# Attention-times-V accumulation, head normalisation split between Vector and GpSimd, deeper probability buffering, and rescheduled attention hand-offs

A Trainium2 kernel in raw Bass, reviewed for correctness before it was run.

## The reference

~~~python
import numpy as np
import jax
import jax.numpy as jnp
def _softmax(x, axis=-1):
    return jax.nn.softmax(x, axis=axis)
def _gelu(x):
    return jax.nn.gelu(x, approximate=True)
def _silu(x):
    return jax.nn.silu(x)
def _sigmoid(x):
    return jax.nn.sigmoid(x)
def _layernorm(x, axis=-1, eps=1e-05):
    m = jnp.mean(x, axis=axis, keepdims=True)
    v = jnp.var(x, axis=axis, keepdims=True)
    return (x - m) / jnp.sqrt(v + eps)
def _scatter_add(tgt, idx, src, axis=0):
    return tgt.at[idx].add(src)
def _segment_sum(src, seg, n):
    return jax.ops.segment_sum(src, seg, n)
kernel_name = 'mk_adj_resnorm_d1_adj_r2_0924a8'
def setup_inputs(seed: int=0):
    np.random.seed(seed)
    _w = jnp.asarray
    def _rec_inputs():
        import jax
        import jax.numpy as jnp
        _gk = jax.random.key(seed)
        x = 7.22e-05 + 1 * jax.random.normal(jax.random.fold_in(_gk, 1), (64, 128, 512), jnp.float32)
        _w = (1.0 + jnp.arange(128, dtype=jnp.float32)) ** (-0.5)
        _w = _w / _w.mean()
        _pij = jnp.clip(0.125 * _w[:, None] * _w[None, :], 0.0, 1.0)
        _a = jax.random.uniform(jax.random.fold_in(_gk, 2), (64, 128, 128)) < _pij
        _a = jnp.logical_or(_a, jnp.eye(128, dtype=bool))
        adj = _a.astype(jnp.int32)
        return (x, adj)
    x, adj = _rec_inputs()
    def _L0_gnn_setup():
        import jax, jax.numpy as jnp
        import numpy as np
        import math
        D_MODEL = 512
        N_HEADS = 16
        D_HEAD = D_MODEL // N_HEADS
        B, S = (4, 1024)
        key = jax.random.key(seed)
        ks = jax.random.split(key, 10)
        x = jax.random.normal(ks[0], (B, S, D_MODEL), dtype=jnp.float32)
        mask = jax.random.randint(ks[1], (B, S, S), 0, 2, dtype=jnp.int32)
        eye = jnp.eye(S, dtype=jnp.int32)[None]
        mask = jnp.maximum(mask, eye)
        std = 1.0 / math.sqrt(D_MODEL)
        Wq = jax.random.normal(ks[2], (D_MODEL, D_MODEL), dtype=jnp.float32) * std
        Wk = jax.random.normal(ks[3], (D_MODEL, D_MODEL), dtype=jnp.float32) * std
        Wv = jax.random.normal(ks[4], (D_MODEL, D_MODEL), dtype=jnp.float32) * std
        Wo = jax.random.normal(ks[5], (D_MODEL, D_MODEL), dtype=jnp.float32) * std
        bq = jnp.zeros((D_MODEL,), dtype=jnp.float32)
        bk = jnp.zeros((D_MODEL,), dtype=jnp.float32)
        bv = jnp.zeros((D_MODEL,), dtype=jnp.float32)
        bo = jnp.zeros((D_MODEL,), dtype=jnp.float32)
        return {'x': x, 'mask': mask, 'Wq': Wq, 'bq': bq, 'Wk': Wk, 'bk': bk, 'Wv': Wv, 'bv': bv, 'Wo': Wo, 'bo': bo}
    _L0_gnn_all = _L0_gnn_setup()
    _L0_gnn_in = {k: v for k, v in _L0_gnn_all.items() if k in ('Wq', 'bq', 'Wk', 'bk', 'Wv', 'bv', 'Wo', 'bo')}
    del _L0_gnn_all
    return {'x': x, 'adj': adj, 'L0_gnn_Wq': _L0_gnn_in['Wq'], 'L0_gnn_bq': _L0_gnn_in['bq'], 'L0_gnn_Wk': _L0_gnn_in['Wk'], 'L0_gnn_bk': _L0_gnn_in['bk'], 'L0_gnn_Wv': _L0_gnn_in['Wv'], 'L0_gnn_bv': _L0_gnn_in['bv'], 'L0_gnn_Wo': _L0_gnn_in['Wo'], 'L0_gnn_bo': _L0_gnn_in['bo']}
def reference(x, adj, L0_gnn_Wq, L0_gnn_bq, L0_gnn_Wk, L0_gnn_bk, L0_gnn_Wv, L0_gnn_bv, L0_gnn_Wo, L0_gnn_bo):
    import jax
    import jax.numpy as jnp
    def _L0_gnn_ref(x, mask, Wq, bq, Wk, bk, Wv, bv, Wo, bo):
        import jax, jax.numpy as jnp
        import numpy as np
        import math
        D_MODEL = 512
        N_HEADS = 16
        D_HEAD = D_MODEL // N_HEADS
        B, S = (4, 1024)
        b, s, _ = x.shape
        scale = 1.0 / math.sqrt(D_HEAD)
        def heads(t):
            return t.reshape(b, s, N_HEADS, D_HEAD).transpose(0, 2, 1, 3)
        q = heads(x @ Wq + bq)
        k = heads(x @ Wk + bk)
        v = heads(x @ Wv + bv)
        scores = jnp.einsum('bhqd,bhkd->bhqk', q, k) * scale
        scores = jnp.where(mask[:, None] == 0, -jnp.inf, scores)
        attn = jax.nn.softmax(scores, axis=-1)
        out = jnp.einsum('bhqk,bhkd->bhqd', attn, v)
        out = out.transpose(0, 2, 1, 3).reshape(b, s, D_MODEL)
        return out @ Wo + bo
    x = _layernorm(x + _L0_gnn_ref(x, adj, L0_gnn_Wq, L0_gnn_bq, L0_gnn_Wk, L0_gnn_bk, L0_gnn_Wv, L0_gnn_bv, L0_gnn_Wo, L0_gnn_bo), axis=-1)
    return x
_drawn_inputs = setup_inputs
def setup_inputs(seed=0):
    import zlib
    import numpy as np
    out = dict(_drawn_inputs(seed))
    spreads = {'L0_gnn_bq': (0.0, 0.271),
     'L0_gnn_bk': (0.0, 0.8),
     'L0_gnn_bv': (0.0, 0.1),
     'L0_gnn_bo': (0.0, 0.1)}
    factors = {}
    for name, (base, spread) in spreads.items():
        noise = np.random.default_rng([zlib.crc32(name.encode()), seed]).standard_normal(out[name].shape)
        drawn = base * np.exp(spread * noise) if base else spread * noise
        out[name] = jnp.asarray(drawn.astype(out[name].dtype))
    for name, factor in factors.items():
        out[name] = (out[name] * factor).astype(out[name].dtype)
    return out
~~~

## The kernel before

This version passed the check below.

~~~python
import math
from contextlib import ExitStack
import concourse.bass as bass
from concourse import mybir
F32 = mybir.dt.float32
F16 = mybir.dt.float16
I32 = mybir.dt.int32
ALU = mybir.AluOpType
ACT = mybir.ActivationFunctionType
P = 128
HEADS = 16
UP = 16.0
P_UP = 1024.0
MASKED = -1e30
EPS = 1e-5
GB = 2
QUAD = 32
def build_program(nc, x_rows, x_cols, adj, w_dram, b_cols, bo, out):
    B, S, D = out.shape
    DH = D // HEADS
    KC = D // P
    HC = HEADS // KC
    NG = B // GB
    SLOTS = GB * KC
    TOK = GB * S
    HW = HC * S
    V_LO, V_HI, V_ONE = 0, DH, 2 * DH
    VC = 2 * DH + 1
    AC = DH + 1
    AS = DH + 2
    VS = 2 * DH + 2
    assert S == P and DH == QUAD and KC == 4 and GB == 2 and NG % 2 == 0 and NG >= 6
    EXP_SCALE = 1.0 / (UP * UP * math.sqrt(DH))
    LAST = NG - 1
    Q, K, V, Y = "q", "k", "v", "y"
    TASKS = ((Q, 0), (Q, 1), (K, 0), (K, 1), (V, 0), (Y, 0), (V, 1), (Y, 1))
    LAG = 3
    RANK = {(Q, 0): 0, (Q, 1): 1, (K, 0): 2, (K, 1): 3, (V, 0): 4, (V, 1): 5}
    N_SPLIT = len(RANK)
    NB = 2
    def unit(g, s):
        return g * SLOTS + s
    def split_no(g, kind, i):
        return g * N_SPLIT + RANK[kind, i]
    def bank_of(kind, i, prologue=False):
        if prologue:
            return RANK[kind, i] % NB
        return TASKS.index((kind, i)) % NB
    def y_bank_of(g, b):
        return b if isinstance(g, int) and g == LAST else bank_of(Y, b)
    def x_half_no(g, h):
        return g * 2 + h
    def batch(g, b):
        return g * GB + b
    def dma_round(g, k):
        return (g // 2 if isinstance(g, int) else k) + 1
    def turn_round(g, s):
        return 2 * g + s // NT + 1
    NT = 4
    def wait(eng, sem, value):
        if not isinstance(value, int) or value > 0:
            eng.wait_ge(sem, value)
    def at_least(g, n):
        return not isinstance(g, int) or g >= n
    def has_next(g):
        return not isinstance(g, int) or g < LAST
    def has_x_next2(g):
        return not isinstance(g, int) or g < LAST - 1
    def back(g, s, lag):
        return (g, s - lag) if s >= lag else (g - 1, s - lag + SLOTS)
    def exists(g):
        return not isinstance(g, int) or g >= 0
    def all_groups(eng, group):
        group(0, 0, 0)
        group(1, 1, 0)
        with eng.Fori(1, NG // 2 - 1) as k:
            group(2 * k, 0, k)
            group(2 * k + 1, 1, k)
        group(NG - 2, 0, NG // 2 - 1)
        group(NG - 1, 1, NG // 2 - 1)
    with ExitStack() as ctx:
        def sb(name, shape, dt):
            return ctx.enter_context(nc.sbuf_tensor(name, shape, dt))
        def ps(name, shape, dt):
            return ctx.enter_context(nc.psum_tensor(name, shape, dt))
        def sem(name):
            return ctx.enter_context(nc.semaphore(name))
        w_land = [sb(f"w_land{i}", [P, KC, D], F32) for i in range(2)]
        w_hi = {n: sb(f"w{n}_hi", [P, KC, D], F16) for n in "qkvo"}
        w_lo = {n: sb(f"w{n}_lo", [P, KC, D], F16) for n in "qkvo"}
        b_raw = sb("b_raw", [P, 3, KC], F32)
        b_qk_up = sb("b_qk_up", [P, 2, KC], F32)
        b_v_wide = sb("b_v_wide", [P, KC, P], F32)
        b_out = sb("b_out", [P, D], F32)
        minus_half = sb("minus_half", [P, 1], F32)
        masked_out = sb("masked_out", [P, 1], F32)
        x_in = [sb(f"x_in{i}", [P, GB, D], F32) for i in range(2)]
        x_res = sb("x_res", [P, 2, GB, D], F32)
        w_raw = {"q": w_land[0], "k": w_land[1], "v": x_res[:].rearrange("p i b d -> p (i b) d"), "o": w_land[0]}
        adj_in = [sb(f"adj_in{i}", [P, GB, S], I32) for i in range(2)]
        mask = [sb(f"mask{i}", [P, GB, S], F32) for i in range(2)]
        xT_raw = sb("xT_raw", [P, KC, TOK], F32)
        xT_hi = [sb(f"xT_hi{i}", [P, KC, TOK], F16) for i in range(2)]
        xT_lo = [sb(f"xT_lo{i}", [P, KC, TOK], F16) for i in range(2)]
        part = {(n, h): [sb(f"{n}T_{h}{i}", [P, KC, TOK], F16) for i in range(2)] for n in "qk" for h in ("hi", "lo")}
        v_parts = [sb(f"v_parts{i}", [P, GB, HEADS, VS], F16) for i in range(2)]
        masked = [sb(f"masked{i}", [P, HC, S], F32) for i in range(2)]
        minus_max = [sb(f"minus_max{i}", [P, HC], F32) for i in range(2)]
        probs = [sb(f"probs{i}", [P, HW], F32) for i in range(2)]
        p_pair = [sb(f"p_pair{i}", [P, 2 * HW], F16) for i in range(2)]
        pT = [sb(f"pT{i}", [P, 2 * HC, S], F16) for i in range(NT)]
        inv_sum = [sb(f"inv_sum{i}", [P, HC], F32) for i in range(2)]
        attn = [sb(f"attn{i}", [P, D], F32) for i in range(2)]
        a_pair = [sb(f"a_pair{i}", [P, 2 * D], F16) for i in range(2)]
        aT = [sb(f"aT{i}", [P, 2 * KC, S], F16) for i in range(2)]
        y = [sb(f"y{i}", [P, D], F32) for i in range(2)]
        stats = [sb(f"stats{i}", [P, 6], F32) for i in range(2)]
        moments = [sb(f"moments{i}", [P, 2], F32) for i in range(2)]
        minus_mean = [sb(f"minus_mean{i}", [P, 1], F32) for i in range(2)]
        var_eps = [sb(f"var_eps{i}", [P, 1], F32) for i in range(2)]
        inv_std = [sb(f"inv_std{i}", [P, 1], F32) for i in range(2)]
        score_ps = [ps(f"score_ps{j}", [P, HC, S], F32) for j in range(HC)]
        proj_ps = [ps(f"proj_ps{i}", [P, D], F32) for i in range(NB)]
        av_ps = [ps(f"av_ps{i}", [P, D], F32) for i in range(2)]
        b_out_ps = av_ps[1]
        av_view = [a[:, 0:HC * AS].rearrange("p (h c) -> p h c", h=HC) for a in av_ps]
        xT_loaded = sem("xT_loaded")
        x_loaded = [sem(f"x_loaded{i}") for i in range(2)]
        adj_loaded = [sem(f"adj_loaded{i}") for i in range(2)]
        w_loaded = {n: [sem(f"w{n}_loaded{c}") for c in range(KC if n == "q" else 1)] for n in "qkvo"}
        bias_loaded = sem("bias_loaded")
        bo_loaded = sem("bo_loaded")
        stored = [sem(f"stored{i}") for i in range(2)]
        p_turned = [sem(f"p_turned{i}") for i in range(NT)]
        a_turned = [sem(f"a_turned{i}") for i in range(2)]
        const_made = sem("const_made")
        ones_made = sem("ones_made")
        w_hi_made = sem("w_hi_made")
        w_lo_made = sem("w_lo_made")
        bias_made = sem("bias_made")
        b_out_mm = sem("b_out_mm")
        b_out_made = sem("b_out_made")
        split_mm = sem("split_mm")
        y_mm = sem("y_mm")
        score_done = sem("score_done")
        av_done = sem("av_done")
        x_hi_done = sem("x_hi_done")
        a_hi_done = sem("a_hi_done")
        split_hi = sem("split_hi")
        exp_done = sem("exp_done")
        p_hi_done = sem("p_hi_done")
        x_lo_done = sem("x_lo_done")
        a_lo_done = sem("a_lo_done")
        split_out = sem("split_out")
        mask_made = sem("mask_made")
        max_done = sem("max_done")
        p_lo_done = sem("p_lo_done")
        inv_done = sem("inv_done")
        norm_done = sem("norm_done")
        y_summed = sem("y_summed")
        stats_done = sem("stats_done")
        moments_done = sem("moments_done")
        res_made = sem("res_made")
        ln_small = sem("ln_small")
        ln_done = sem("ln_done")
        vector_goes = sem("vector_goes")
        gpsimd_goes = sem("gpsimd_goes")
        sync_goes = sem("sync_goes")
        def low_part_x(eng, g, h, par):
            eng.wait_ge(x_hi_done, x_half_no(g, h) + 1)
            half = slice(h * KC // 2, (h + 1) * KC // 2)
            eng.tensor_tensor(xT_lo[par][:, half], xT_raw[:, half], xT_hi[par][:, half],
                              ALU.subtract).then_inc(x_lo_done, 1)
        block = ctx.enter_context(nc.Block())
        @block.sync
        def _(sp):
            def load_x(g, par):
                sp.dma_start(x_in[par][:], x_rows[g]).then_inc(x_loaded[par], 16)
            def load_xT(g):
                sp.dma_start(xT_raw[:], x_cols[g]).then_inc(xT_loaded, 16)
            def load_adj(g, par):
                sp.dma_start(adj_in[par][:], adj[g]).then_inc(adj_loaded[par], 16)
            def load_w(n):
                for c, loaded in enumerate(w_loaded[n]):
                    rows = slice(c, c + 1) if len(w_loaded[n]) > 1 else slice(0, KC)
                    sp.dma_start(w_raw[n][:, rows], w_dram["qkvo".index(n), :, rows]).then_inc(loaded, 16)
            def turn_probs(g, s):
                u = unit(g, s)
                sp.wait_ge(p_lo_done, u + 1)
                sp.sem_inc(sync_goes, 1)
                wait(sp, av_done, u - NT + 1)
                sp.sem_inc(sync_goes, 1)
                sp.dma_start_transpose(pT[s % NT][:], p_pair[s % 2][:]).then_inc(p_turned[s % NT], 16)
            def turn_attn(g, b):
                n = batch(g, b)
                sp.wait_ge(a_lo_done, n + 1)
                sp.sem_inc(sync_goes, 1)
                wait(sp, y_mm, n - 1)
                sp.sem_inc(sync_goes, 1)
                sp.dma_start_transpose(aT[b][:], a_pair[b][:]).then_inc(a_turned[b], 16)
            def store(g, b):
                sp.wait_ge(ln_done, batch(g, b) + 1)
                sp.dma_start(out[batch(g, b)], y[b][:]).then_inc(stored[b], 16)
            def group(g, par, k):
                nxt = 1 - par
                for s in range(SLOTS):
                    before, slot = back(g, s, 1)
                    if exists(before):
                        turn_probs(before, slot)
                    if s == 0 and has_next(g):
                        if at_least(g, 1):
                            sp.wait_ge(mask_made, g)
                        load_adj(g + 1, nxt)
                    if s == 0 and has_x_next2(g):
                        sp.wait_ge(x_lo_done, x_half_no(g + 2, 0))
                        load_xT(g + 2)
                    if s == 1 and at_least(g, 1):
                        if has_next(g):
                            sp.wait_ge(res_made, batch(g, 0))
                            load_x(g + 1, nxt)
                    if s in (1, 4) and at_least(g, 1):
                        turn_attn(g - 1, s // 4)
                    if s in (0, 2) and at_least(g, 2):
                        store(g - 2, s // 2)
            load_xT(0)
            load_w("q")
            sp.dma_start(b_raw[:], b_cols[:]).then_inc(bias_loaded, 16)
            load_w("k")
            load_w("v")
            sp.wait_ge(x_lo_done, 2)
            load_xT(1)
            load_adj(0, 0)
            sp.wait_ge(w_lo_made, KC)
            load_w("o")
            sp.dma_start(b_out[:], bo.partition_broadcast(P)).then_inc(bo_loaded, 16)
            load_x(0, 0)
            load_x(1, 1)
            all_groups(sp, group)
            turn_probs(LAST, SLOTS - 1)
            store(LAST - 1, 0)
            turn_attn(LAST, 0)
            store(LAST - 1, 1)
            turn_attn(LAST, 1)
            for b in range(GB):
                store(LAST, b)
            for b in range(GB):
                sp.wait_ge(stored[b], 16 * NG)
        @block.gpsimd
        def _(pool):
            def residual(g, b, par, k):
                pool.wait_ge(x_loaded[par], 16 * dma_round(g, k))
                if at_least(g, 2):
                    pool.wait_ge(y_summed, batch(g - 2, b) + 1)
                pool.tensor_tensor(x_res[:, par, b], x_in[par][:, b], b_out[:], ALU.add).then_inc(res_made, 1)
            def normalize(g, b):
                n = batch(g, b)
                pool.wait_ge(moments_done, n + 1)
                pool.sem_inc(gpsimd_goes, 1)
                pool.tensor_scalar(minus_mean[b][:], moments[b][:, 0:1], -1.0, 0.0, ALU.mult,
                                   ALU.add).then_inc(ln_small, 1)
                pool.tensor_scalar(var_eps[b][:], moments[b][:, 1:2], 1.0, EPS, ALU.mult,
                                   ALU.add).then_inc(ln_small, 1)
                pool.wait_ge(ln_small, n * 3 + 2)
                pool.tensor_tensor(inv_std[b][:], var_eps[b][:], minus_half[:], ALU.pow).then_inc(ln_small, 1)
                pool.wait_ge(ln_small, n * 3 + 3)
                pool.sem_inc(gpsimd_goes, 1)
                pool.tensor_scalar(y[b][:], y[b][:], minus_mean[b][:], inv_std[b][:], ALU.add,
                                   ALU.mult).then_inc(ln_done, 1)
            def group(g, par, k):
                for s in range(SLOTS):
                    if s == 1 and at_least(g, 2):
                        normalize(g - 2, 1)
                    if s == 2:
                        if not at_least(g, 1):
                            pool.wait_ge(b_out_made, 1)
                        residual(g, 0, par, k)
                    if s == 4:
                        residual(g, 1, par, k)
                    if s in (3, 6) and has_x_next2(g):
                        low_part_x(pool, g + 2, (s - 3) // 3, par)
                    if s == 7 and at_least(g, 1):
                        normalize(g - 1, 0)
            pool.memset(minus_half[:], -0.5).then_inc(const_made, 1)
            pool.memset(masked_out[:], MASKED).then_inc(const_made, 1)
            pool.wait_ge(const_made, 2)
            all_groups(pool, group)
            normalize(LAST - 1, 1)
            normalize(LAST, 0)
            normalize(LAST, 1)
        @block.scalar
        def _(act):
            def high_part_x(g, h, par):
                act.wait_ge(xT_loaded, 16 * (g + 1))
                if at_least(g, 2):
                    act.wait_ge(split_mm, split_no(g - 2, V, 1) + 1)
                half = slice(h * KC // 2, (h + 1) * KC // 2)
                act.activation(xT_hi[par][:, half], xT_raw[:, half], ACT.Copy).then_inc(x_hi_done, 1)
            def high_part_attn(g, b):
                n = batch(g, b)
                act.wait_ge(norm_done, unit(g, KC * (b + 1)))
                if at_least(g, 1):
                    act.wait_ge(a_turned[b], 16 * g)
                act.activation(a_pair[b][:, 0:D], attn[b][:], ACT.Copy, scale=UP).then_inc(a_hi_done, 1)
            def high_part_bank(g, kind, i, par, prologue=False):
                act.wait_ge(split_mm, split_no(g, kind, i) + 1)
                src = proj_ps[bank_of(kind, i, prologue)]
                if kind == V:
                    if at_least(g, 2):
                        act.wait_ge(av_done, unit(g - 1, 0))
                    act.activation(v_parts[par][:, i, :, V_HI:V_HI + DH], src[:].rearrange("p (h d) -> p h d", h=HEADS),
                                   ACT.Copy).then_inc(split_hi, 1)
                    return
                if at_least(g, 2):
                    act.wait_ge(score_done, unit(g - 1, 0))
                row = 0 if kind == Q else 1
                for c in range(2):
                    m = 2 * i + c
                    ins = act.activation(part[kind, "hi"][par][:, m, :], src[:, c * TOK:(c + 1) * TOK], ACT.Identity,
                                         bias=b_qk_up[:, row, m:m + 1])
                ins.then_inc(split_hi, 1)
            def exponentials(g, s):
                u = unit(g, s)
                act.wait_ge(max_done, u + 1)
                wait(act, p_lo_done, u - 1)
                for j in range(HC):
                    ins = act.activation(probs[s % 2][:, j * S:(j + 1) * S], masked[s % 2][:, j], ACT.Exp,
                                         bias=minus_max[s % 2][:, j:j + 1], scale=-1.0)
                ins.then_inc(exp_done, 1)
            def high_part_probs(g, s):
                act.wait_ge(exp_done, unit(g, s) + 1)
                before, slot = back(g, s, 2)
                if exists(before):
                    act.wait_ge(p_turned[slot % NT], 16 * turn_round(before, slot))
                act.activation(p_pair[s % 2][:, 0:HW], probs[s % 2][:], ACT.Copy, scale=P_UP).then_inc(p_hi_done, 1)
            def group(g, par, k):
                nxt = 1 - par
                for s in range(SLOTS):
                    if s in (0, 4) and at_least(g, 1):
                        high_part_attn(g - 1, s // 4)
                    if s > 0 and TASKS[s - 1][0] != Y and has_next(g):
                        high_part_bank(g + 1, *TASKS[s - 1], nxt)
                    exponentials(g, s)
                    high_part_probs(g, s)
                    if s in (2, 5) and has_x_next2(g):
                        high_part_x(g + 2, (s - 2) // 3, par)
            for h in range(2):
                high_part_x(0, h, 0)
            act.wait_ge(ones_made, 2)
            for n in "qkvo":
                for c in range(KC):
                    if c < len(w_loaded[n]):
                        act.wait_ge(w_loaded[n][c], 16)
                    act.activation(w_hi[n][:, c], w_raw[n][:, c], ACT.Copy, scale=UP).then_inc(w_hi_made, 1)
                if n == "k":
                    act.wait_ge(bias_made, 1)
                    high_part_bank(0, Q, 0, 0, True)
                    high_part_bank(0, Q, 1, 0, True)
                if n == "v":
                    high_part_bank(0, K, 0, 0, True)
                    high_part_bank(0, K, 1, 0, True)
                    for h in range(2):
                        high_part_x(1, h, 1)
                    high_part_bank(0, V, 0, 0, True)
                    high_part_bank(0, V, 1, 0, True)
            all_groups(act, group)
            high_part_attn(LAST, 0)
            high_part_attn(LAST, 1)
        @block.vector
        def _(dve):
            def low_part_attn(g, b):
                dve.wait_ge(a_hi_done, batch(g, b) + 1)
                dve.scalar_tensor_tensor(out=a_pair[b][:, D:2 * D], in0=attn[b][:], scalar=UP, in1=a_pair[b][:, 0:D],
                                         op0=ALU.mult, op1=ALU.subtract).then_inc(a_lo_done, 1)
            def low_part_bank(g, kind, i, par, prologue=False):
                dve.wait_ge(split_hi, split_no(g, kind, i) + 1)
                src = proj_ps[bank_of(kind, i, prologue)]
                if kind == V:
                    dve.tensor_tensor(v_parts[par][:, i, :, V_LO:V_LO + DH],
                                      src[:].rearrange("p (h d) -> p h d", h=HEADS),
                                      v_parts[par][:, i, :, V_HI:V_HI + DH], ALU.subtract).then_inc(split_out, 1)
                    return
                row = 0 if kind == Q else 1
                for c in range(2):
                    m = 2 * i + c
                    ins = dve.scalar_tensor_tensor(out=part[kind, "lo"][par][:, m, :], in0=src[:, c * TOK:(c + 1) * TOK],
                                                   scalar=b_qk_up[:, row, m:m + 1], in1=part[kind, "hi"][par][:, m, :],
                                                   op0=ALU.add, op1=ALU.subtract)
                ins.then_inc(split_out, 1)
            def low_part_probs(g, s):
                dve.wait_ge(p_hi_done, unit(g, s) + 1)
                dve.scalar_tensor_tensor(out=p_pair[s % 2][:, HW:2 * HW], in0=probs[s % 2][:], scalar=P_UP,
                                         in1=p_pair[s % 2][:, 0:HW], op0=ALU.mult,
                                         op1=ALU.subtract).then_inc(p_lo_done, 1)
            def masked_max(g, s, par):
                u = unit(g, s)
                dve.wait_ge(score_done, u + 1)
                wait(dve, exp_done, u - 1)
                if s == 0:
                    dve.wait_ge(mask_made, g + 1)
                dve.sem_inc(vector_goes, 1)
                for j in range(HC):
                    ins = dve.tensor_tensor_reduce(masked[s % 2][:, j], score_ps[j][:, s % HC], mask[par][:, s // KC],
                                                   -EXP_SCALE, 3.0e38, ALU.add, ALU.min,
                                                   minus_max[s % 2][:, j:j + 1])
                ins.then_inc(max_done, 1)
            def head_norm(g, s):
                u = unit(g, s)
                b, c = s // KC, s % KC
                dve.wait_ge(av_done, u + 1)
                dve.reciprocal(inv_sum[s % 2][:], av_view[s % 2][:, :, DH]).then_inc(inv_done, 1)
                dve.wait_ge(inv_done, u + 1)
                if c == 0 and at_least(g, 1):
                    dve.wait_ge(a_lo_done, batch(g - 1, b) + 1)
                dve.tensor_tensor(attn[b][:, c * P:(c + 1) * P].rearrange("p (h d) -> p h d", h=HC),
                                  av_view[s % 2][:, :, 0:DH],
                                  inv_sum[s % 2][:].unsqueeze(2).to_broadcast([P, HC, DH]),
                                  ALU.mult).then_inc(norm_done, 1)
            def y_and_moments(g, b, par):
                n = batch(g, b)
                dve.wait_ge(y_mm, n + 1)
                dve.wait_ge(res_made, n + 1)
                if at_least(g, 1):
                    dve.wait_ge(stored[b], 16 * g)
                dve.scalar_tensor_tensor(out=y[b][:], in0=proj_ps[y_bank_of(g, b)][:], scalar=1.0 / (UP * UP),
                                         in1=x_res[:, par, b], op0=ALU.mult, op1=ALU.add).then_inc(y_summed, 1)
                dve.wait_ge(y_summed, n + 1)
                dve.bn_stats(stats[b][:], y[b][:]).then_inc(stats_done, 1)
                dve.wait_ge(stats_done, n + 1)
                if at_least(g, 1):
                    dve.wait_ge(ln_done, batch(g - 1, b) + 1)
                dve.sem_inc(vector_goes, 1)
                dve.bn_aggr(moments[b][:], stats[b][:]).then_inc(moments_done, 1)
            def make_mask(g, par, k):
                dve.wait_ge(adj_loaded[par], 16 * dma_round(g, k))
                if at_least(g, 2):
                    dve.wait_ge(max_done, unit(g - 1, 0))
                dve.scalar_tensor_tensor(out=mask[par][:].rearrange("p b t -> p (b t)"),
                                         in0=adj_in[par][:].rearrange("p b t -> p (b t)"), scalar=0.0,
                                         in1=masked_out[:].to_broadcast([P, TOK]), op0=ALU.is_equal,
                                         op1=ALU.mult).then_inc(mask_made, 1)
            def group(g, par, k):
                nxt = 1 - par
                for s in range(SLOTS):
                    masked_max(g, s, par)
                    before, slot = back(g, s, 1)
                    if exists(before):
                        low_part_probs(before, slot)
                    if s in (1, 4) and at_least(g, 1):
                        low_part_attn(g - 1, s // 4)
                    if s > 0 and TASKS[s - 1][0] != Y and has_next(g):
                        low_part_bank(g + 1, *TASKS[s - 1], nxt)
                    before, slot = back(g, s, LAG + 1)
                    if exists(before):
                        head_norm(before, slot)
                    if s == 0 and at_least(g, 2):
                        y_and_moments(g - 2, 1, par)
                    if s == 6 and at_least(g, 1):
                        y_and_moments(g - 1, 0, nxt)
                    if s == 1 and not at_least(g, 1):
                        dve.wait_ge(b_out_mm, 1)
                        dve.wait_ge(bo_loaded, 16)
                        dve.tensor_tensor(b_out[:], b_out_ps[:], b_out[:], ALU.add).then_inc(b_out_made, 1)
                    if s == 7 and has_next(g):
                        make_mask(g + 1, nxt, k + par)
            for i in range(2):
                dve.memset(v_parts[i][:, :, :, V_ONE:VC], UP).then_inc(ones_made, 1)
            for h in range(2):
                low_part_x(dve, 0, h, 0)
            for i, n in enumerate("qkvo"):
                if n == "o":
                    dve.wait_ge(const_made, 2)
                    make_mask(0, 0, 0)
                for c in range(KC):
                    dve.wait_ge(w_hi_made, i * KC + c + 1)
                    dve.scalar_tensor_tensor(out=w_lo[n][:, c], in0=w_raw[n][:, c], scalar=UP, in1=w_hi[n][:, c],
                                             op0=ALU.mult, op1=ALU.subtract).then_inc(w_lo_made, 1)
                if n == "q":
                    dve.wait_ge(bias_loaded, 16)
                    dve.tensor_scalar(b_qk_up[:], b_raw[:, 0:2], UP, None, ALU.mult).then_inc(bias_made, 1)
                    dve.tensor_copy(b_v_wide[:], b_raw[:, 2].unsqueeze(2).to_broadcast([P, KC, P])).then_inc(bias_made, 1)
                if n == "k":
                    dve.wait_ge(bias_made, 1)
                    low_part_bank(0, Q, 0, 0, True)
                    low_part_bank(0, Q, 1, 0, True)
                if n == "v":
                    low_part_bank(0, K, 0, 0, True)
                    low_part_bank(0, K, 1, 0, True)
                    for h in range(2):
                        low_part_x(dve, 1, h, 1)
                    low_part_bank(0, V, 0, 0, True)
                    low_part_bank(0, V, 1, 0, True)
            all_groups(dve, group)
            low_part_probs(LAST, SLOTS - 1)
            head_norm(LAST, SLOTS - 4)
            low_part_attn(LAST, 0)
            y_and_moments(LAST - 1, 1, 1 - LAST % 2)
            head_norm(LAST, SLOTS - 3)
            head_norm(LAST, SLOTS - 2)
            head_norm(LAST, SLOTS - 1)
            low_part_attn(LAST, 1)
            y_and_moments(LAST, 0, LAST % 2)
            y_and_moments(LAST, 1, LAST % 2)
        @block.tensor
        def _(pe):
            def mm(dst, lhsT, rhs, first, last):
                return pe.matmul(dst, lhsT, rhs, start=first, stop=last)
            def weight_made(kind, ki):
                pe.wait_ge(w_lo_made, "qkvo".index(kind) * KC + ki + 1)
            def qk_bank(kind, half, dst, par, fresh):
                for c in range(2):
                    cols = slice((2 * half + c) * P, (2 * half + c + 1) * P)
                    o = dst[:, c * TOK:(c + 1) * TOK]
                    for ki in range(KC):
                        if fresh and c == 0:
                            weight_made(kind, ki)
                        hi, lo = w_hi[kind][:, ki, cols], w_lo[kind][:, ki, cols]
                        mm(o, hi, xT_hi[par][:, ki], ki == 0, False)
                        mm(o, hi, xT_lo[par][:, ki], False, False)
                        ins = mm(o, lo, xT_hi[par][:, ki], False, ki == KC - 1)
                return ins
            def v_bank(b, dst, par, fresh):
                toks = slice(b * S, (b + 1) * S)
                for ki in range(KC):
                    if fresh:
                        weight_made(V, ki)
                    mm(dst[:], xT_hi[par][:, ki, toks], w_hi[V][:, ki], ki == 0, False)
                    mm(dst[:], xT_hi[par][:, ki, toks], w_lo[V][:, ki], False, False)
                    ins = mm(dst[:], xT_lo[par][:, ki, toks], w_hi[V][:, ki], False, ki == KC - 1)
                return ins
            def split_bank(g, kind, i, par, fresh=False, prologue=False):
                dst = proj_ps[bank_of(kind, i, prologue)]
                if kind == V:
                    ins = v_bank(i, dst, par, fresh)
                else:
                    ins = qk_bank(kind, i, dst, par, fresh)
                ins.then_inc(split_mm, 1)
            def y_bank(g, b):
                pe.wait_ge(a_turned[b], 16 * (g + 1))
                dst = proj_ps[y_bank_of(g, b)]
                for ki in range(KC):
                    if not at_least(g, 1):
                        weight_made("o", ki)
                    mm(dst[:], aT[b][:, ki], w_hi["o"][:, ki], ki == 0, False)
                    mm(dst[:], aT[b][:, ki], w_lo["o"][:, ki], False, False)
                    ins = mm(dst[:], aT[b][:, KC + ki], w_hi["o"][:, ki], False, ki == KC - 1)
                ins.then_inc(y_mm, 1)
            def step_bank(g, s, par):
                kind, i = TASKS[s]
                nxt = 1 - par
                if kind == Y:
                    if not at_least(g, 1):
                        return
                    if i == 1:
                        pe.wait_ge(y_summed, batch(g - 1, 0) + 1)
                    elif has_next(g):
                        pe.wait_ge(split_out, split_no(g + 1, K, 1) + 1)
                    else:
                        pe.wait_ge(y_summed, batch(g - 2, 1) + 1)
                    y_bank(g - 1, i)
                    return
                if not has_next(g):
                    return
                if s == 0:
                    pe.wait_ge(x_lo_done, x_half_no(g + 2, 0))
                if s >= 2:
                    pe.wait_ge(split_out, split_no(g + 1, *TASKS[s - 2]) + 1)
                elif not at_least(g, 1):
                    pe.wait_ge(split_out, split_no(g, V, s) + 1)
                elif s == 0:
                    pe.wait_ge(split_out, split_no(g, V, 1) + 1)
                elif at_least(g, 2):
                    pe.wait_ge(y_summed, batch(g - 2, 1) + 1)
                else:
                    pe.wait_ge(split_out, split_no(g, K, 1) + 1)
                split_bank(g + 1, kind, i, nxt)
            def scores(g, s, par):
                u = unit(g, s)
                b, c = s // KC, s % KC
                if s == 0:
                    pe.wait_ge(split_out, split_no(g, K, 1) + 1)
                wait(pe, max_done, u)
                toks = slice(b * S, (b + 1) * S)
                for n, (qh, kh) in enumerate((("hi", "hi"), ("hi", "lo"), ("lo", "hi"), ("lo", "lo"))):
                    for j in range(HC):
                        rows = slice(QUAD * j, QUAD * (j + 1))
                        ins = mm(score_ps[j][:, s % HC], part[Q, qh][par][rows, c, toks], part[K, kh][par][rows, c, toks],
                                 n == 0, n == 3)
                ins.then_inc(score_done, 1)
            def attend(g, s, par):
                u = unit(g, s)
                b, c = s // KC, s % KC
                pe.wait_ge(p_turned[s % NT], 16 * turn_round(g, s))
                wait(pe, norm_done, u - 1)
                if c == 0:
                    pe.wait_ge(split_out, split_no(g, V, b) + 1)
                if isinstance(g, int) and u == 1:
                    pe.wait_ge(b_out_made, 1)
                for j in range(HC):
                    h = HC * c + j
                    o = av_view[s % 2][:, j, 0:AC]
                    mm(o, pT[s % NT][:, j], v_parts[par][:, b, h, V_HI:VC], True, False)
                    mm(o, pT[s % NT][:, HC + j], v_parts[par][:, b, h, V_HI:VC], False, False)
                    ins = mm(o[:, 0:DH], pT[s % NT][:, j], v_parts[par][:, b, h, V_LO:V_LO + DH], False, True)
                ins.then_inc(av_done, 1)
            def group(g, par, k):
                nxt = 1 - par
                for s in range(SLOTS):
                    step_bank(g, s, par)
                    before, slot = back(g, s, LAG)
                    if not has_next(g) and s < SLOTS - 1:
                        scores(g, s + 1, par)
                    if exists(before):
                        attend(before, slot, par if s >= LAG else nxt)
                    if has_next(g):
                        if s < SLOTS - 1:
                            scores(g, s + 1, par)
                        else:
                            scores(g + 1, 0, nxt)
            pe.wait_ge(x_lo_done, 2)
            for kind, i in RANK:
                if kind != Q:
                    pe.wait_ge(split_out, split_no(0, kind, i) - 1)
                split_bank(0, kind, i, 0, fresh=i == 0, prologue=True)
            pe.wait_ge(w_loaded["o"][0], 16)
            pe.wait_ge(bias_made, 2)
            for ki in range(KC):
                ins = mm(b_out_ps[:], b_v_wide[:, ki], w_raw["o"][:, ki], ki == 0, ki == KC - 1)
            ins.then_inc(b_out_mm, 1)
            scores(0, 0, 0)
            all_groups(pe, group)
            attend(LAST, SLOTS - 3, LAST % 2)
            attend(LAST, SLOTS - 2, LAST % 2)
            y_bank(LAST, 0)
            attend(LAST, SLOTS - 1, LAST % 2)
            pe.wait_ge(y_summed, batch(LAST - 1, 1) + 1)
            y_bank(LAST, 1)
def layouts(x, adj, weights, biases, bo):
    import numpy as np
    B, S, D = x.shape
    KC = D // P
    return {
        "x_rows": x.reshape(B // GB, GB, S, D).transpose(0, 2, 1, 3),
        "x_cols": x.reshape(B // GB, GB * S, KC, P).transpose(0, 3, 2, 1),
        "adj": adj.reshape(B // GB, GB, S, S).transpose(0, 2, 1, 3),
        "weights": np.stack([w.reshape(KC, P, D).transpose(1, 0, 2) for w in weights]),
        "biases": np.stack([b.reshape(KC, P).T for b in biases], axis=1),
        "bo": bo,
    }
def kernel(x, adj, L0_gnn_Wq, L0_gnn_bq, L0_gnn_Wk, L0_gnn_bk, L0_gnn_Wv, L0_gnn_bv, L0_gnn_Wo, L0_gnn_bo):
    import numpy as np
    import concourse.bacc as bacc
    from concourse.bass_utils import run_bass_kernel_spmd
    nc = bacc.Bacc("TRN2", target_bir_lowering=False, num_devices=1)
    x, adj, bo = np.asarray(x), np.asarray(adj), np.asarray(L0_gnn_bo)
    weights = [np.asarray(w) for w in (L0_gnn_Wq, L0_gnn_Wk, L0_gnn_Wv, L0_gnn_Wo)]
    biases = [np.asarray(b) for b in (L0_gnn_bq, L0_gnn_bk, L0_gnn_bv)]
    arrays = {n: np.ascontiguousarray(a) for n, a in layouts(x, adj, weights, biases, bo).items()}
    args = [nc.dram_tensor(n, a.shape, mybir.dt.from_np(a.dtype), kind="ExternalInput").ap()
            for n, a in arrays.items()]
    out = nc.dram_tensor("out", x.shape, F32, kind="ExternalOutput").ap()
    build_program(nc, *args, out)
    return run_bass_kernel_spmd(nc, [arrays], core_ids=[0]).results[0]["out"]
~~~

## The change

The attend step now multiplies the high half of the probabilities by the low V part, the high V part and the ones column in a single 65-column matmul. A second matmul adds the low half of the probabilities against the high V part and the ones, so each head needs two matmuls instead of three. Vector normalises both partial outputs into `attn_parts`, and GpSimd adds them into `attn`. `p_pair` grows to four buffers, and the attention split, its transpose and the mask build move to other slots so that engines wait less on one another.

~~~diff
--- before.py
+++ after.py
@@ -25,10 +25,8 @@
     TOK = GB * S
     HW = HC * S
     V_LO, V_HI, V_ONE = 0, DH, 2 * DH
     VC = 2 * DH + 1
-    AC = DH + 1
-    AS = DH + 2
     VS = 2 * DH + 2
     assert S == P and DH == QUAD and KC == 4 and GB == 2 and NG % 2 == 0 and NG >= 6
     EXP_SCALE = 1.0 / (UP * UP * math.sqrt(DH))
     LAST = NG - 1
@@ -106,11 +104,12 @@
         v_parts = [sb(f"v_parts{i}", [P, GB, HEADS, VS], F16) for i in range(2)]
         masked = [sb(f"masked{i}", [P, HC, S], F32) for i in range(2)]
         minus_max = [sb(f"minus_max{i}", [P, HC], F32) for i in range(2)]
         probs = [sb(f"probs{i}", [P, HW], F32) for i in range(2)]
-        p_pair = [sb(f"p_pair{i}", [P, 2 * HW], F16) for i in range(2)]
+        p_pair = [sb(f"p_pair{i}", [P, 2 * HW], F16) for i in range(NT)]
         pT = [sb(f"pT{i}", [P, 2 * HC, S], F16) for i in range(NT)]
         inv_sum = [sb(f"inv_sum{i}", [P, HC], F32) for i in range(2)]
+        attn_parts = [sb(f"attn_parts{i}", [P, HC, 2 * DH], F32) for i in range(2)]
         attn = [sb(f"attn{i}", [P, D], F32) for i in range(2)]
         a_pair = [sb(f"a_pair{i}", [P, 2 * D], F16) for i in range(2)]
         aT = [sb(f"aT{i}", [P, 2 * KC, S], F16) for i in range(2)]
         y = [sb(f"y{i}", [P, D], F32) for i in range(2)]
@@ -122,9 +121,9 @@
         score_ps = [ps(f"score_ps{j}", [P, HC, S], F32) for j in range(HC)]
         proj_ps = [ps(f"proj_ps{i}", [P, D], F32) for i in range(NB)]
         av_ps = [ps(f"av_ps{i}", [P, D], F32) for i in range(2)]
         b_out_ps = av_ps[1]
-        av_view = [a[:, 0:HC * AS].rearrange("p (h c) -> p h c", h=HC) for a in av_ps]
+        av_view = [a[:, 0:HC * VS].rearrange("p (h c) -> p h c", h=HC) for a in av_ps]
         xT_loaded = sem("xT_loaded")
         x_loaded = [sem(f"x_loaded{i}") for i in range(2)]
         adj_loaded = [sem(f"adj_loaded{i}") for i in range(2)]
         w_loaded = {n: [sem(f"w{n}_loaded{c}") for c in range(KC if n == "q" else 1)] for n in "qkvo"}
@@ -159,8 +158,9 @@
         norm_done = sem("norm_done")
         y_summed = sem("y_summed")
         stats_done = sem("stats_done")
         moments_done = sem("moments_done")
+        attn_done = sem("attn_done")
         res_made = sem("res_made")
         ln_small = sem("ln_small")
         ln_done = sem("ln_done")
         vector_goes = sem("vector_goes")
@@ -189,9 +189,9 @@
                 sp.wait_ge(p_lo_done, u + 1)
                 sp.sem_inc(sync_goes, 1)
                 wait(sp, av_done, u - NT + 1)
                 sp.sem_inc(sync_goes, 1)
-                sp.dma_start_transpose(pT[s % NT][:], p_pair[s % 2][:]).then_inc(p_turned[s % NT], 16)
+                sp.dma_start_transpose(pT[s % NT][:], p_pair[s % NT][:]).then_inc(p_turned[s % NT], 16)
             def turn_attn(g, b):
                 n = batch(g, b)
                 sp.wait_ge(a_lo_done, n + 1)
                 sp.sem_inc(sync_goes, 1)
@@ -217,10 +217,10 @@
                     if s == 1 and at_least(g, 1):
                         if has_next(g):
                             sp.wait_ge(res_made, batch(g, 0))
                             load_x(g + 1, nxt)
-                    if s in (1, 4) and at_least(g, 1):
-                        turn_attn(g - 1, s // 4)
+                    if s in (2, 5) and at_least(g, 1):
+                        turn_attn(g - 1, s // 5)
                     if s in (0, 2) and at_least(g, 2):
                         store(g - 2, s // 2)
             load_xT(0)
             load_w("q")
@@ -251,8 +251,16 @@
                 pool.wait_ge(x_loaded[par], 16 * dma_round(g, k))
                 if at_least(g, 2):
                     pool.wait_ge(y_summed, batch(g - 2, b) + 1)
                 pool.tensor_tensor(x_res[:, par, b], x_in[par][:, b], b_out[:], ALU.add).then_inc(res_made, 1)
+            def attn_sum(g, s):
+                b, c = s // KC, s % KC
+                pool.wait_ge(norm_done, unit(g, s) + 1)
+                if c == 0 and at_least(g, 1):
+                    pool.wait_ge(a_lo_done, batch(g - 1, b) + 1)
+                pool.tensor_tensor(attn[b][:, c * P:(c + 1) * P].rearrange("p (h d) -> p h d", h=HC),
+                                   attn_parts[s % 2][:, :, V_LO:V_LO + DH], attn_parts[s % 2][:, :, V_HI:V_HI + DH],
+                                   ALU.add).then_inc(attn_done, 1)
             def normalize(g, b):
                 n = batch(g, b)
                 pool.wait_ge(moments_done, n + 1)
                 pool.sem_inc(gpsimd_goes, 1)
@@ -267,8 +275,11 @@
                 pool.tensor_scalar(y[b][:], y[b][:], minus_mean[b][:], inv_std[b][:], ALU.add,
                                    ALU.mult).then_inc(ln_done, 1)
             def group(g, par, k):
                 for s in range(SLOTS):
+                    before, slot = back(g, s, LAG + 1)
+                    if exists(before):
+                        attn_sum(before, slot)
                     if s == 1 and at_least(g, 2):
                         normalize(g - 2, 1)
                     if s == 2:
                         if not at_least(g, 1):
@@ -283,9 +294,12 @@
             pool.memset(minus_half[:], -0.5).then_inc(const_made, 1)
             pool.memset(masked_out[:], MASKED).then_inc(const_made, 1)
             pool.wait_ge(const_made, 2)
             all_groups(pool, group)
+            attn_sum(LAST, SLOTS - 4)
             normalize(LAST - 1, 1)
+            for s in range(SLOTS - 3, SLOTS):
+                attn_sum(LAST, s)
             normalize(LAST, 0)
             normalize(LAST, 1)
         @block.scalar
         def _(act):
@@ -296,9 +310,9 @@
                 half = slice(h * KC // 2, (h + 1) * KC // 2)
                 act.activation(xT_hi[par][:, half], xT_raw[:, half], ACT.Copy).then_inc(x_hi_done, 1)
             def high_part_attn(g, b):
                 n = batch(g, b)
-                act.wait_ge(norm_done, unit(g, KC * (b + 1)))
+                act.wait_ge(attn_done, unit(g, KC * (b + 1)))
                 if at_least(g, 1):
                     act.wait_ge(a_turned[b], 16 * g)
                 act.activation(a_pair[b][:, 0:D], attn[b][:], ACT.Copy, scale=UP).then_inc(a_hi_done, 1)
             def high_part_bank(g, kind, i, par, prologue=False):
@@ -327,21 +341,21 @@
                                          bias=minus_max[s % 2][:, j:j + 1], scale=-1.0)
                 ins.then_inc(exp_done, 1)
             def high_part_probs(g, s):
                 act.wait_ge(exp_done, unit(g, s) + 1)
-                before, slot = back(g, s, 2)
+                before, slot = back(g, s, NT)
                 if exists(before):
                     act.wait_ge(p_turned[slot % NT], 16 * turn_round(before, slot))
-                act.activation(p_pair[s % 2][:, 0:HW], probs[s % 2][:], ACT.Copy, scale=P_UP).then_inc(p_hi_done, 1)
+                act.activation(p_pair[s % NT][:, 0:HW], probs[s % 2][:], ACT.Copy, scale=P_UP).then_inc(p_hi_done, 1)
             def group(g, par, k):
                 nxt = 1 - par
                 for s in range(SLOTS):
-                    if s in (0, 4) and at_least(g, 1):
-                        high_part_attn(g - 1, s // 4)
                     if s > 0 and TASKS[s - 1][0] != Y and has_next(g):
                         high_part_bank(g + 1, *TASKS[s - 1], nxt)
                     exponentials(g, s)
                     high_part_probs(g, s)
+                    if s in (0, 4) and at_least(g, 1):
+                        high_part_attn(g - 1, s // 4)
                     if s in (2, 5) and has_x_next2(g):
                         high_part_x(g + 2, (s - 2) // 3, par)
             for h in range(2):
                 high_part_x(0, h, 0)
@@ -387,10 +401,10 @@
                                                    op0=ALU.add, op1=ALU.subtract)
                 ins.then_inc(split_out, 1)
             def low_part_probs(g, s):
                 dve.wait_ge(p_hi_done, unit(g, s) + 1)
-                dve.scalar_tensor_tensor(out=p_pair[s % 2][:, HW:2 * HW], in0=probs[s % 2][:], scalar=P_UP,
-                                         in1=p_pair[s % 2][:, 0:HW], op0=ALU.mult,
+                dve.scalar_tensor_tensor(out=p_pair[s % NT][:, HW:2 * HW], in0=probs[s % 2][:], scalar=P_UP,
+                                         in1=p_pair[s % NT][:, 0:HW], op0=ALU.mult,
                                          op1=ALU.subtract).then_inc(p_lo_done, 1)
             def masked_max(g, s, par):
                 u = unit(g, s)
                 dve.wait_ge(score_done, u + 1)
@@ -404,17 +418,14 @@
                                                    minus_max[s % 2][:, j:j + 1])
                 ins.then_inc(max_done, 1)
             def head_norm(g, s):
                 u = unit(g, s)
-                b, c = s // KC, s % KC
                 dve.wait_ge(av_done, u + 1)
-                dve.reciprocal(inv_sum[s % 2][:], av_view[s % 2][:, :, DH]).then_inc(inv_done, 1)
+                dve.reciprocal(inv_sum[s % 2][:], av_view[s % 2][:, :, V_ONE]).then_inc(inv_done, 1)
                 dve.wait_ge(inv_done, u + 1)
-                if c == 0 and at_least(g, 1):
-                    dve.wait_ge(a_lo_done, batch(g - 1, b) + 1)
-                dve.tensor_tensor(attn[b][:, c * P:(c + 1) * P].rearrange("p (h d) -> p h d", h=HC),
-                                  av_view[s % 2][:, :, 0:DH],
-                                  inv_sum[s % 2][:].unsqueeze(2).to_broadcast([P, HC, DH]),
+                wait(dve, attn_done, u - 1)
+                dve.tensor_tensor(attn_parts[s % 2][:], av_view[s % 2][:, :, 0:2 * DH],
+                                  inv_sum[s % 2][:].unsqueeze(2).to_broadcast([P, HC, 2 * DH]),
                                   ALU.mult).then_inc(norm_done, 1)
             def y_and_moments(g, b, par):
                 n = batch(g, b)
                 dve.wait_ge(y_mm, n + 1)
@@ -444,12 +455,12 @@
                     masked_max(g, s, par)
                     before, slot = back(g, s, 1)
                     if exists(before):
                         low_part_probs(before, slot)
-                    if s in (1, 4) and at_least(g, 1):
-                        low_part_attn(g - 1, s // 4)
                     if s > 0 and TASKS[s - 1][0] != Y and has_next(g):
                         low_part_bank(g + 1, *TASKS[s - 1], nxt)
+                    if s in (2, 5) and at_least(g, 1):
+                        low_part_attn(g - 1, s // 5)
                     before, slot = back(g, s, LAG + 1)
                     if exists(before):
                         head_norm(before, slot)
                     if s == 0 and at_least(g, 2):
@@ -459,9 +470,9 @@
                     if s == 1 and not at_least(g, 1):
                         dve.wait_ge(b_out_mm, 1)
                         dve.wait_ge(bo_loaded, 16)
                         dve.tensor_tensor(b_out[:], b_out_ps[:], b_out[:], ALU.add).then_inc(b_out_made, 1)
-                    if s == 7 and has_next(g):
+                    if s == 4 and has_next(g):
                         make_mask(g + 1, nxt, k + par)
             for i in range(2):
                 dve.memset(v_parts[i][:, :, :, V_ONE:VC], UP).then_inc(ones_made, 1)
             for h in range(2):
@@ -596,12 +607,11 @@
                 if isinstance(g, int) and u == 1:
                     pe.wait_ge(b_out_made, 1)
                 for j in range(HC):
                     h = HC * c + j
-                    o = av_view[s % 2][:, j, 0:AC]
-                    mm(o, pT[s % NT][:, j], v_parts[par][:, b, h, V_HI:VC], True, False)
-                    mm(o, pT[s % NT][:, HC + j], v_parts[par][:, b, h, V_HI:VC], False, False)
-                    ins = mm(o[:, 0:DH], pT[s % NT][:, j], v_parts[par][:, b, h, V_LO:V_LO + DH], False, True)
+                    mm(av_view[s % 2][:, j, 0:VC], pT[s % NT][:, j], v_parts[par][:, b, h, 0:VC], True, False)
+                    ins = mm(av_view[s % 2][:, j, V_HI:VC], pT[s % NT][:, HC + j], v_parts[par][:, b, h, V_HI:VC],
+                             False, True)
                 ins.then_inc(av_done, 1)
             def group(g, par, k):
                 nxt = 1 - par
                 for s in range(SLOTS):
@@ -629,10 +639,10 @@
             scores(0, 0, 0)
             all_groups(pe, group)
             attend(LAST, SLOTS - 3, LAST % 2)
             attend(LAST, SLOTS - 2, LAST % 2)
+            attend(LAST, SLOTS - 1, LAST % 2)
             y_bank(LAST, 0)
-            attend(LAST, SLOTS - 1, LAST % 2)
             pe.wait_ge(y_summed, batch(LAST - 1, 1) + 1)
             y_bank(LAST, 1)
 def layouts(x, adj, weights, biases, bo):
     import numpy as np
~~~

## The check

The check is the build for the chip, then a run in the instruction-level simulator with its race detector on. The run must end, and the outputs must be finite and agree with the reference within bounds. The ways it can end:

A. it passes
B. a data race: two accesses to the same memory (SBUF, PSUM or DRAM) that nothing orders, a PSUM bank conflict among them
C. a semaphore race: a wait that different increments can meet, or an increment or clear that is not ordered with a wait and can change what the wait sees
D. deadlock or hang: instructions wait on each other for ever, whether the build finds the cycle, the simulator stops, or the run times out
E. NaN or inf turns up in an output or on the way
F. wrong values: finite, but they differ from the reference by more than the check allows
G. a read of memory that was never written or still holds another tile's data, or an access out of bounds
H. the build refuses the kernel: no space, an operand or instruction that the hardware rules do not allow, or a check of the builder such as low-precision accumulation
I. the chip stops the program with an error

## The review, before the run

Unit number u = 8g + s. `LAG + 1` = 4, so Vector and GpSimd both handle unit u-4 in step u.

**PSUM accumulation.** Each head takes 66 columns and 4·66 = 264 fp32, which fits one bank of 512. The first matmul starts the group over columns 0..64, and the second adds on 32..64. As the Trainium skill's PSUM page describes, a start clears the bank's written bits but not its data. Head j is finished before head j+1 starts, so that clear is harmless.

The stop matmul covers only part of the group. The old code did the same: its sum column lay outside the last matmul. Columns 0..63 and 64 are written before they are read, and column 65 is never read. `v_parts` column 64 comes from the memset of ones, and `split_out` covers both V parts.

**av_ps reuse.** `wait(pe, norm_done, u - 1)` holds attend(u) until unit u-2 has been multiplied out. The reciprocal precedes that multiply through `inv_done`. Unit 1 still waits for `b_out_made`, which protects the shared bank.

**attn_parts (two buffers).** Vector writes after `wait(dve, attn_done, u - 1)`, so unit u-2 has been summed. GpSimd reads after `norm_done` ≥ u+1. Only GpSimd increments `attn_done`, once per unit.

**attn.** GpSimd overwrites it at c == 0 after `a_lo_done` ≥ batch(g-1,b)+1. That increment follows Vector's read directly and ScalarE's read through `a_hi_done`. ScalarE waits for `attn_done` ≥ 8g+4(b+1), which is exactly all four chunks. `low_part_attn` is ordered through `a_hi_done`.

**p_pair (four buffers).** All users index it with `s % NT`. ScalarE waits for the transpose of u-4, and `turn_round` = 2g + s//4 + 1 is the right count for that semaphore. Transpose u+4 needs `av_done` ≥ u+1, and attend(u) has already waited for transpose u. Two DMAs on one `p_turned` semaphore are therefore never in flight together. `probs` keeps two buffers behind `p_lo_done` ≥ u-1.

**Order and deadlock.**
- Vector step u needs only the first operation of GpSimd step u-2.
- GpSimd's other waits look back: `normalize(g-2,1)` at (g,1) needs Vector (g,0), and `normalize(g-1,0)` at (g,7) needs Vector (g,6).
- `low_part_x` at (g,3) and (g,6) needs ScalarE (g,2) and (g,5).
- `turn_attn(g-1,1)` at SP (g,5) traces back through Vector (g,5), ScalarE (g,4), GpSimd (g,3), Vector (g,3), PE (g,2) and SP (g,0), with no cycle.
- `y_bank(g-1,0)` at PE (g,5) needs SP (g,2), and `y_bank(g-1,1)` at PE (g,7) needs SP (g,5).
- `make_mask(g+1)` at s = 4 needs the adjacency load from SP (g,0). Its `max_done` ≥ 8g is already met.

**Tail.** This area deserves the least trust.
- PE's `attend(LAST, 7)` needs `head_norm(LAST, 5)`. That follows `low_part_attn(LAST, 0)` and `y_and_moments(LAST-1, 1)`, and neither needs `y_bank(LAST, 0)`.
- GpSimd runs `attn_sum(LAST, 4)`, then `normalize(LAST-1, 1)`, then sums 5 to 7.
- `head_norm(LAST, 6)` needs sum 4. `head_norm(LAST, 7)` needs sum 5, which sits behind a normalize whose moments Vector has already produced.
- `high_part_attn(LAST, 1)` needs all 256 sums, which is what GpSimd makes.

**Build and space.** New SBUF is 4 KiB for `p_pair` plus 2 KiB for `attn_parts`, giving about 154 KB per partition against roughly 208 KiB usable on the Trainium skill's SBUF page. The added sizes are multiples of 32 bytes, so transpose alignment holds. GpSimd touches only SBUF here. `AC` and `AS` have no uses left.

**Numerics.** The same three products are summed, and both halves are scaled by the same reciprocal. The remaining fp32 rounding difference is negligible.

Chances: A 0.90, B 0.03, C 0.01, D 0.03, E 0.005, F 0.01, G 0.005, H 0.01, I 0.00.

Forecast: A

## The result

The version passed the check. It also gave the right result on a Trainium2 chip.

## Which parts matter

Each of these was run through the same check:

- the change without its part at lines 300 to 339 (from `act.wait_ge(norm_done, unit(g, KC * (b + 1)))`) of the kernel before: read memory that it had not written, or went out of bounds ("RuntimeError: Attempt to read data for sbuf tensor p_pair2 (id: 52) accessed memory that's uninitialized")
- the change without its part at lines 344 to 416 (from `if s in (2, 5) and has_x_next2(g):`) of the kernel before: failed with a data race ("RaceCondition: Single-core race (core 0) / WRITE(p_pair0) without proper synchronization with prior op READ(p_pair0) that updates p_turned0 to 16, but this WRITE only waited on p_turned0 >= 0. The prior op is SDMA packets on HWDGE queue of SP (qSPDynamicHW) engines 0,1,2,3,4,5,6,7,8,9,10,11,12,13,14,15 (#16 on engine 0). / Prior Instruction I-74 :  SP DmaTransposeAnt out=[dt.float16@pT0_set:[[1024, 128], [128, 8], [1, 128]]] in=[dt.float16@p_pair0_set:[[1024, 128], [1, 1024]]] tile_src_rows=16 tile_src_cols=128  update:S[p_turned0]+=16")

## Why

**The four `p_pair` buffers: the two runs decide here.** ScalarE writes the high half, Vector reads it and writes the low half, and SP transposes both. All three index with `s % NT`. Of the three, only ScalarE waits on `p_turned`, through `back(g, s, NT)` and `act.wait_ge(p_turned[slot % NT], 16 * turn_round(before, slot))`. `low_part_probs` itself waits only for `p_hi_done`, so it borrows ScalarE's wait, which is for the buffer that ScalarE is about to fill. From unit 4 on, Vector's earlier `head_norm` of unit u-4 also follows that transpose, through `av_done`. Neither covers the transpose of unit u-2.

With the ScalarE part left out, ScalarE goes back to two buffers. For unit 2 it fills `p_pair0`, while `low_part_probs` takes `p_pair2[:, 0:HW]` as `in1`. Nothing has written that, and the tool reports `p_pair2` as uninitialized.

With the Vector part left out, ScalarE's unit 2 goes to `p_pair2`. Unit -2 does not exist, so ScalarE makes no transpose wait. Vector then writes the low half of `p_pair0`, which the transpose of unit 0 may still be reading. The message fits: the write "only waited on p_turned0 >= 0". It does not name the writer. Vector follows by count, since ScalarE returns to `p_pair0` only at unit 4, after its wait for 16.

With both parts in, the reuse distance is four and the awaited transpose is that of unit u-4. Keeping `back(g, s, 2)` with four buffers would make ScalarE wait for the transpose of unit u-2, which the reuse does not need (not run).

**`attn_parts`.** Vector overwrites the buffer of unit u-2 after `wait(dve, attn_done, u - 1)`, and GpSimd reads unit u after `pool.wait_ge(norm_done, unit(g, s) + 1)`. Each semaphore has one incrementing engine and one increment per unit. Without the `attn_done` wait, Vector could overwrite parts that GpSimd is still adding (not run).

**`attn`.** Its writer is now GpSimd, so the `a_lo_done` guard moved there with it. ScalarE now waits for `attn_done` ≥ 8g + 4(b+1), which is all four chunks of the batch. Had it kept `norm_done`, it could read a chunk GpSimd had not yet added (not run alone). The first run restores that old wait, but the tool stops on `p_pair2` first.

**PSUM sums.** The first matmul starts columns 0 to 64, and the second adds onto 32 to 64. Columns 0 to 31 hold P_hi·V_lo, 32 to 63 hold P_hi·V_hi + P_lo·V_hi, and 64 holds the row sum. The Trainium skill's PSUM page says a start clears the written bits of the whole bank. Each head therefore has to finish before the next head's start, and the loop over `j` does that. Four heads of 66 columns take 264 of the bank's 512 fp32. Reading the sum at the old index `DH` would take a V column (not run).

**Moved slots.** `attn_sum` is the first operation of each GpSimd step. `low_part_attn` and `turn_attn` moved together to s = 2 and 5, with `s // 5` giving 0 and 1. `make_mask(g + 1)` at s = 4 needs the load that SP issues in step 0. In the tail, GpSimd places `attn_sum(LAST, SLOTS - 4)` before `normalize(LAST - 1, 1)`, which matches Vector's order.

**Not settled.** Both leave-out runs stop at Vector's work on unit 2, in its step 3. `head_norm` for unit 0 comes later, in step 4. They therefore show nothing about `attn_parts`, the GpSimd sum, the moved slots or the tail. Those rest on the full pass and on reading. No time is shown.

## On a chip

A simulator pass is no proof for the chip; here the version also gave the right result on a Trainium2 chip, as the result states. Old written bits in PSUM should not matter, because every head's group begins with a start matmul; this rests on the code and the PSUM rule named above.

## The review in hindsight

The forecast was right. The deciding step was "All users index it with `s % NT`", together with the check that ScalarE waits for the transpose of u-4. The two leave-out runs break that agreement, once on each side. They leave out other edits too, but by reading they stop before those are reached.

One real gap remains in that paragraph. It gives ScalarE's wait but never says how Vector's write of the low half is ordered after the old transpose: through `p_hi_done`, and from unit 4 on also through the `av_done` wait of the earlier `head_norm`. The second run shows a race when Vector's index goes back to two buffers, a distance that neither wait covers.

A smaller gap is that the list of GpSimd's other waits leaves out `residual`, which waits for `x_loaded` and `y_summed`. Its `y_summed` for batch (g-2, 1) comes from Vector in step 0 of group g, before `residual(g, 1)` in step 4, so it looks back as well.

The review gave least trust to the tail. The full pass supports its trace there, but neither leave-out run tests it.

## What to carry to other kernels

When a ring of buffers is deepened, list every engine that touches it and check that index and reuse wait changed together in all of them; the two runs here show an uninitialized read or a race when one engine keeps the old count. Look for an engine whose order is borrowed from another engine's wait, and check that the wait covers the buffer which the borrowing engine addresses. When one PSUM group uses matmuls of different widths, check which columns the start covers and that no other group in that bank and quadrant is still open.
